# A change to a kernel

A Trainium2 kernel in raw Bass. Each change is traced through the code before it is run; then its result is given, and at the end why.

## The inputs

The reference program's inputs, by name, type and shape:

~~~text
x: float32 [6250, 256]
src: int32 [100000]
dst: int32 [100000]
edge_weight: float32 [100000]
L0_gnn_W: float32 [256, 256]
L0_gnn_b: float32 [256]
L0_mix_Wq: float32 [256, 256]
L0_mix_Wkv: float32 [512, 256]
L0_mix_Wproj: float32 [256, 256]
L0_mix_bproj: float32 [256]
L0_ffn_Wg: float32 [8, 256]
L0_ffn_bg: float32 [8]
L0_ffn_W1: float32 [8, 1024, 256]
L0_ffn_b1: float32 [8, 1024]
L0_ffn_W2: float32 [8, 256, 1024]
L0_ffn_b2: float32 [8, 256]
~~~

## The kernel

This version passes the check below. Parts that the changes do not touch are left out, as marked.

~~~python
import numpy as np
import concourse.bass as bass
from concourse import mybir
from contextlib import ExitStack
F32, F16, I32, U32, U16 = (mybir.dt.float32, mybir.dt.float16, mybir.dt.int32, mybir.dt.uint32, mybir.dt.uint16)
ALU = mybir.AluOpType
ACT = mybir.ActivationFunctionType
AX = mybir.AxisListType
P = 128
N, D = 6250, 256
NT = -(-N // P)
TAIL = N - (NT - 1) * P
NP = NT * P
E = 100000
EF = E // P
ER = E - EF * P
GT, NG = 28, 28
EC = GT * NG
RUN, SC, PC = 8, 32, 4
KG, RPT = SC // RUN, P // RUN
RUNS = (E + NG * NT * (RUN - 1)) // RUN
ETM = (RUNS + NT * (RPT - 1)) // RPT
UG, HG, OG, BG, LEAD = 12, 8, 4, 3, 6
GAIN = 6
ET = -(-ETM // (2 * UG)) * 2 * UG
assert EC > EF and GT * P + NT * (RUN - 1) <= SC * P
NE, H, TOP = 8, 1024, 2
MT = (TOP * N + NE * (P - 1)) // P
HB = H // P
DH = D // P
HEAD = 32
EPS = 1e-5
DEN_MIN = 1e-6
MISC = 3888
REC = 2440
CH = DH * NE * H // 1024
ROW = 2 * D + 2 * NE
class Arena:
    def __init__(self, t, cols):
        self.t, self.at, self.cols = t, 0, cols
    def take(self, n, dt=F32):
        words = n if dt in (F32, I32, U32) else -(-n // 2)
        words += words % 2
        a = self.t[:, self.at:self.at + words]
        self.at += words
        assert self.at <= self.cols, (self.at, self.cols)
        return (a if dt == F32 else a.bitcast(dt))[:, 0:n]
class Core:
    pass
def part_of(at, n):
    return slice(at, at + n) if isinstance(at, int) else bass.ds(at, n)
def matrix(a, n, m):
    return a.rearrange("p (n m) -> p n m", n=n, m=m)
class Chain:
    def __init__(self, e, sem):
        self.e, self.sem, self.n, self.k = e, sem, 0, 0
    def enter(self, i, per):
        self.before = self.n + self.k
        self.n, self.k, self.per = self.before + i * per, 0, per
    def leave(self, trips):
        assert self.k == self.per, (self.k, self.per)
        self.n, self.k = self.before + trips * self.per, 0
    def add(self, ins):
        self.k += 1
        ins.then_inc(self.sem, 1)
    def sync(self):
        self.e.wait_ge(self.sem, self.n + self.k)
    def link(self, ins):
        self.add(ins)
        self.sync()
def build(nc, A, out):
    ctx = ExitStack()
    with ctx:
        c = Core()
        c.sem = nc.alloc_semaphore
        sb = lambda name, n, dt=F32: ctx.enter_context(nc.sbuf_tensor(name, [P, n], dt))
        c.acc = sb("acc", NT * D)
        c.big = sb("big", 4 * 8192)
        c.rec = sb("rec", REC, I32)
        c.pos = sb("pos", ET, I32)
        c.misc = sb("misc", MISC)
        k = Arena(sb("consts", 656), 656)
        c.ident = k.take(P)
        c.ident16 = k.take(P, F16)
        c.before = k.take(P, F16)
        c.column = k.take(P)
        c.idx = [k.take(UG, I32) for _ in range(2)]
        c.valid = k.take(1)
        c.column16 = k.take(P, F16)
# ... lines 90 to 93 left out
        ps = ctx.enter_context(nc.psum_tensor("ps", [P, 8 * 512], F32))
        c.bank = [ps[:, 512 * i:512 * i + 512] for i in range(8)]
        c.wide = [ps[:, 1024 * i:1024 * i + 1024] for i in range(4)]
        wide16 = c.big[:, :].bitcast(F16)
# ... lines 98 to 101 left out
        dram = lambda name, shape, dt=F32: nc.dram_tensor(name, shape, dt).ap()
# ... lines 103 to 116 left out
    def __init__(self, j, u, more=True):
        self.j, self.u, self.i, self.more = j, u, j * 4 + u, more
        self.fresh = isinstance(j, int) and j == 0
    def next(self):
        return Turn(self.j + self.u // 3, (self.u + 1) % 4)
def fours(e, steps, body):
    assert steps % 4 == 0
    for u in range(4):
        body(Turn(0, u))
    with e.Fori(1, steps // 4 - 1) as j:
        for u in range(4):
            body(Turn(j, u))
    for u in range(4):
        body(Turn(steps // 4 - 1, u, u < 3))
def rank(nc, c, A):
# ... lines 132 to 159 left out
    masks = [ring.take(SC * GT, U16) for _ in range(2)]
    assert ring.at <= NT * EC // 2 and cleared < NT
    pairs = pieces.bitcast(I32)[:, :, :, 0]
    prod32 = [p.bitcast(I32) for p in prod]
# ... lines 164 to 170 left out
    most2, clamp, s_f, both = (big.take(4) for _ in range(4))
# ... lines 172 to 187 left out
    prefix = [c.wide[u] for u in (1, 2, 0)]
    firsts, begins, diffs = c.bank[4][:, 0:NG], c.bank[4][:, 64:65], c.bank[4][:, 128:128 + NG]
    sort_ps = [c.bank[u][:, 0:PC * SC] for u in range(2)]
    tr_ps = [c.bank[4 + u][:, 0:D] for u in range(2)]
    z_ps = [c.bank[6 + u][:, 0:D] for u in range(2)]
    dest_at = matrix(c.bank[6][:, 0:2 * NG * KG], NG * KG, 2)
    Z = NT // (NG // 4)
    SHARE = ((0, 1), (2, 3), (4, 5), (6,))
    def passed(e, sem, s, m):
        if not (s.fresh and m < 2):
            e.wait_ge(sem, s.j * Z + (m if m == 0 else m - 1))
    def stored(e, sems, s, m):
        if m >= 2:
            e.wait_ge(sems[m % 2], 64 * s.j + 16 * (m // 2) if m % 2 == 0 else 48 * s.j + 16 * (m // 2))
        elif not s.fresh:
            e.wait_ge(sems[m], 16 * (4 - m) * s.j)
    S = lambda name: c.sem("rank_" + name)
# ... lines 205 to 222 left out
    KR = SC * P // RUN
    with nc.Block(no_gpsimd_drain=True) as block:
# ... lines 225 to 244 left out
            def store(s):
                for m in SHARE[s.u]:
                    e.wait_ge(s_xt, s.j * Z + m + 1)
                    e.dma_start(c.xT_d[bass.ds((s.j * Z + m) * P, P), :].rearrange("p (h n) -> p h n", h=DH),
                                xT[m % 2]).then_inc(s_xs[m % 2], 16)
                for m in SHARE[s.u]:
                    e.wait_ge(s_zo, s.j * Z + m + 1)
                    e.dma_start(c.z_d[bass.ds((s.j * Z + m) * P, P), :], zo[m % 2]).then_inc(s_zs[m % 2], 16)
# ... lines 253 to 293 left out
            def indicate(n):
                if n >= 2:
                    e.wait_ge(s_dest, n - 1)
                e.tensor_scalar(ind[n % 2], kio, first_run[:, n:n + 1], None, ALU.is_ge).then_inc(s_ind, 1)
# ... lines 298 to 307 left out
            def scatter(s):
                e.wait_ge(s_what, s.i + 1)
                for n in range(KG):
                    k = s.i * KG + n
                    e.indirect_dma_start(out=c.rec_d, out_offset=bass.IndirectOffsetOnAxis(ap=to[:, k:k + 1], axis=0),
                                         in_=what[s.u][:, n * RUN * PC:(n + 1) * RUN * PC],
                                         in_offset=None).then_inc(s_sc[s.u], 16)
# ... lines 315 to 319 left out
        def _(e):
# ... lines 321 to 344 left out
            e.wait_ge(s_mt, 1)
            v.link(e.tensor_reduce(clamp[0:2, 0:1], c.bank[7][0:2, 0:P], AX.X, ALU.max))
            v.link(e.tensor_scalar(clamp[0:2, 0:1], clamp[0:2, 0:1], 2.0 ** -60, 2.0 ** 60, ALU.max, ALU.min))
            v.link(e.tensor_scalar(bits[0:2, 0:1], clamp[0:2, 0:1].bitcast(I32), 0x7F800000, None, ALU.bitwise_and))
# ... lines 349 to 352 left out
            e.wait_ge(s_mb, 1)
            v.add(e.tensor_copy(c.gscale, c.bank[7][:, 256:258]))
            v.link(e.tensor_copy(both, c.bank[7][:, 256:260]))
            e.tensor_tensor(c.gain, both[:, 2:3], both[:, 3:4], ALU.mult).then_inc(s_scale, 1)
            e.wait_ge(s_cnt, 1)
# ... lines 358 to 437 left out
            def column(s):
                across = lambda a: a.rearrange("p (n a) -> p n a", a=1)
                e.tensor_tensor(col_hot[s.u % 2], one(col_no).to_broadcast([P, GT, SC]),
                                across(col16[:, part_of(s.i * GT, GT)]).to_broadcast([P, GT, SC]), ALU.is_equal).then_inc(s_col, 1)
# ... lines 442 to 490 left out
            def norm(s, m):
                passed(e, s_tr, s, m)
                at = s.j * Z + m
                e.activation(xn[m % 2], c.acc3[:, part_of(at, 1), :], ACT.Identity, bias=c.nbias[:, part_of(at, 1)],
                             scale=c.rstd[:, part_of(at, 1)]).then_inc(s_xn, 1)
            def turned(s, m):
                e.wait_ge(s_tr, s.j * Z + m + 1)
                passed(e, s_z, s, m)
                stored(e, s_xs, s, m)
                e.copy(xT[m % 2], matrix(tr_ps[m % 2], DH, P)).then_inc(s_xt, 1)
            def high(s, m):
                e.wait_ge(s_z, s.j * Z + m + 1)
                stored(e, s_zs, s, m)
                e.activation(zo[m % 2][:, 0:D], z_ps[m % 2], ACT.Copy, scale=c.gscale[:, 1:2]).then_inc(s_zh, 1)
            for m in SHARE[0]:
                norm(Turn(0, 0), m)
            def mask(s):
                e.wait_ge(s_col, s.i + 1)
                if not (s.fresh and s.u < 2):
                    e.wait_ge(s_prod, s.i - 1)
                e.activation(matrix(masks[s.u % 2], GT, SC), col_hot[s.u % 2], ACT.Copy, scale=65535.0).then_inc(s_mask, 1)
# ... lines 512 to 514 left out
            def evict(s):
                e.wait_ge(s_sorted, s.i + 1)
                if not s.fresh:
                    e.wait_ge(s_sc[s.u], 16 * KG * s.j)
                e.copy(what[s.u].rearrange("p (c k) -> p c k", k=PC),
                       matrix(sort_ps[s.u % 2], PC, SC).rearrange("p k c -> p c k")).then_inc(s_what, 1)
            def sorting(s):
                for m in SHARE[s.u]:
                    turned(s, m)
                for m in SHARE[s.u]:
                    high(s, m)
                if s.more:
                    n = s.next()
                    for m in SHARE[n.u]:
                        norm(n, m)
                    mask(n)
                evict(s)
            fours(e, NG, sorting)
        @block.tensor
        def _(e):
# ... lines 535 to 546 left out
            e.wait_ge(s_max, 2)
            e.transpose(c.bank[7][0:2, 0:P], most2[:, 0:2], c.ident).then_inc(s_mt, 1)
            e.wait_ge(s_mr, 1)
            e.matmul(c.bank[7][:, 256:260], ones_row[0:2, :], both[0:2, :], start=True, stop=True).then_inc(s_mb, 1)
            e.wait_ge(s_runs, 1)
            e.matmul(firsts, before_f, fresh_runs, start=True, stop=True)
# ... lines 553 to 555 left out
            def turn(s, m):
                e.wait_ge(s_xn, s.j * Z + m + 1)
                passed(e, s_xt, s, m)
                for h in range(DH):
                    l = e.transpose(tr_ps[m % 2][:, h * P:h * P + P], xn[m % 2][:, h * P:h * P + P], c.ident)
                l.then_inc(s_tr, 1)
            def z(s, m):
                e.wait_ge(s_xt, s.j * Z + m + 1)
                passed(e, s_zo, s, m)
                for h in range(DH):
                    l = e.matmul(z_ps[m % 2], xT[m % 2][:, h, :], wz[:, h, :], start=h == 0, stop=h == DH - 1)
                l.then_inc(s_z, 1)
            def places(b):
                if b >= 3:
                    e.wait_ge(s_pos, b - 2)
                for x, y in cols:
                    e.matmul(prefix[b % 3][:, x:y], c.before, onehot[:, b, x:y], start=True, stop=False)
                for part in (lo16, hi16):
                    for x, y in cols:
                        l = e.matmul(prefix[b % 3][:, x:y], pick1[:, b, :], part[:, x:y], start=False, stop=part is hi16)
                l.then_inc(s_pre, 1)
            def reach(g):
                e.wait_ge(s_ind, g + 1)
                for n in range(KG):
                    l = e.matmul(dest_at[:, g * KG + n, :], ind[g % 2][:, n * P:n * P + P], dd16[:, g, :], start=True, stop=True)
                l.then_inc(s_dest, 1)
# ... lines 582 to 594 left out
            def gather(s):
                u = s.u % 2
                e.wait_ge(s_prod, s.i + 1)
                e.wait_ge(s_hots, s.i + 1)
                if not (s.fresh and s.u < 2):
                    e.wait_ge(s_what, s.i - 1)
                for n in range(GT):
                    l = e.matmul(matrix(sort_ps[u], PC, SC), slot_hot[u][:, :, n], prod[u][:, n, :, :],
                                 start=n == 0, stop=n == GT - 1)
                l.then_inc(s_sorted, 1)
            def sorting(s):
                for m in SHARE[s.u]:
                    turn(s, m)
                for m in SHARE[s.u]:
                    z(s, m)
                gather(s)
            fours(e, NG, sorting)
class Step:
    def __init__(self, j, u, more=True):
        self.j, self.u, self.more, self.i = j, u, more, j * 2 + u
        self.zero = isinstance(j, int) and j == u == 0
        self.fresh = isinstance(j, int) and j == 0
    def next(self):
        return Step(self.j + self.u, 1 - self.u)
    def later(self, n):
        return Step(self.j + n // 2, self.u, self.more)
    def prev(self):
        return Step(self.j - 1 + self.u, 1 - self.u)
def paired(e, steps, body, chain=None, per=0):
    assert steps % 2
    body(Step(0, 0))
    body(Step(0, 1))
    with e.Fori(1, steps // 2) as j:
        if chain:
            chain.enter(j - 1, 2 * per)
        for u in range(2):
            body(Step(j, u))
    if chain:
        chain.leave(steps // 2 - 1)
    body(Step(steps // 2, 0, False))
def edges(c):
    return matrix(c.rec[:, 0:2 * ET].bitcast(F16), ET, 4)
def collect(nc, c):
    misc = Arena(c.big, 32768)
    TR = -(-ET // P)
    loaded = [misc.take(P * PC, F16) for _ in range(TR)]
    q_i, dst_i = (misc.take(ET, I32) for _ in range(2))
    parts = [c.bank[k][:, :].bitcast(F16)[:, 0:ET] for k in range(PC)]
    S = lambda name: c.sem("collect_" + name)
    s_load, s_blk, s_tr, s_v, s_q, s_w = map(S, ("load", "blk", "tr", "vector", "q", "w"))
# ... lines 645 to 647 left out
        def _(e):
            for r in range(TR):
                k = min(P, ET - r * P)
                e.dma_start(loaded[r][0:k, :], c.rec_d[r * P * RPT:(r * P + k) * RPT, :].rearrange(
                    "(t s) w -> t (s w)", s=RPT)).then_inc(s_load, 16)
            e.dma_start(c.pos[0:1, :], c.blk_d).then_inc(s_blk, 16)
            e.wait_ge(s_blk, 16)
        @block.tensor
        def _(e):
            e.wait_ge(s_load, 16 * TR)
            for k in (1, 0, 2, 3):
                for r in range(TR):
                    n = min(P, ET - r * P)
                    l = e.transpose(parts[k][:, r * P:r * P + n], matrix(loaded[r], P, PC)[0:n, :, k], c.ident16[0:n, 0:n])
                l.then_inc(s_tr, 1)
        @block.scalar
        def _(e):
            e.wait_ge(s_tr, 1)
            e.copy(q_i, parts[1]).then_inc(s_q, 1)
            for k in (2, 3):
                e.wait_ge(s_tr, k + 1)
                e.copy(marks[:, :, k], parts[k]).then_inc(s_w, 1)
        @block.vector
        def _(e):
            v = Chain(e, s_v)
            e.wait_ge(s_q, 1)
            v.add(e.tensor_scalar(dst_i, q_i, 7, None, ALU.logical_shift_right))
            v.link(e.tensor_scalar(q_i, q_i, P - 1, None, ALU.bitwise_and))
            e.wait_ge(s_tr, 2)
            v.add(e.scalar_tensor_tensor(out=marks.bitcast(U16)[:, :, 0], in0=parts[0], scalar=4.0, in1=dst_i,
                                         op0=ALU.mult, op1=ALU.add))
            v.add(e.tensor_copy(marks[:, :, 1], q_i))
            e.wait_ge(s_w, 2)
            v.sync()
def graph(nc, c, A):
    misc, more = Arena(c.misc, MISC), Arena(c.rec, REC)
    more.t = c.rec[:, :].bitcast(F32)
    more.at = 2 * ET
    rows = [misc.take(2 * D, F16) for _ in range(UG)]
    near = [matrix(misc.take(UG * 3), UG, 3) for _ in range(2)]
    hot = [matrix((misc if k < 5 else more).take(2 * P, F16), 2, P) for k in range(HG)]
    same = [(more if k else misc).take(P, F16) for k in range(OG)]
    marks = edges(c)
    CW, CN = 512, 32
    big = Arena(c.big, CN * CW)
    raw1 = c.big[:, CN * CW:2 * CN * CW]
    staged = [raw1[:, (CN - 4 + u) * CW:(CN - 3 + u) * CW] for u in range(4)]
    staged_last = [c.rec[:, u * CW:(u + 1) * CW].bitcast(F32) for u in (0, 1, 2, 0)]
    raw2 = [big.take(CW) for _ in range(4)]
    wq, wk, wv, wp = (matrix(big.take(DH * D), DH, D) for _ in range(4))
    xT = [matrix(big.take(D), DH, P) for _ in range(4)]
    turned = [big.take(D) for _ in range(2)]
    ex = [big.take(D) for _ in range(2)]
    kf, qf = [big.take(D) for _ in range(2)], [matrix(big.take(D), DH, P) for _ in range(2)]
    vo = [matrix(big.take(DH * (P + 1)), DH, P + 1) for _ in range(2)]
    sums = matrix(big.take(DH * (P + 4)), DH, P + 4)
    heads, head = big.take(P), big.take(4)
    den, a = big.take(NE), big.take(D)
    aT = matrix(big.take(D), DH, P)
    bias, added, ones, zeros = big.take(D), big.take(D), big.take(P), big.take(D + 4)
    most, biases = big.take(2 * CN), big.take(NE * HB)
    most2, clamp, s_f, both = (big.take(4) for _ in range(4))
    bits = big.take(2, I32)
    flat = {k: A[k].rearrange("p a b -> p (a b)") for k in ("w1T", "w2T")}
    turns, LOOPS, B0, L0, L1 = ET // UG, ET // (2 * UG), 13, 27, 32
    tiles_of = lambda at: min(2 * UG, ETM - at * 2 * UG)
    assert UG < tiles_of(LOOPS - 1)
    M2, M9, LAST = 8, 16, 25
    assert 4 * B0 >= NT + 3 and 4 * (L0 - B0) >= NT + 5 and L1 + 5 <= LOOPS and 24 * L1 >= 3 * CW // 2
    out_ps = [c.bank[k][:, 0:D] for k in range(BG)]
    ctx_ps, tr_ps = matrix(c.bank[3][:, 0:DH * (P + 1)], DH, P + 1), c.bank[3][:, 0:D]
    k_ps, q_ps = [c.bank[4 + u][:, 0:D] for u in range(2)], [matrix(c.bank[4 + u][:, 0:D], DH, P) for u in range(2)]
    v_ps, pj_ps = c.bank[6][:, 0:D], c.bank[7][:, 0:D]
    nd_ps = matrix(c.bank[6][:, 0:DH * (P + 4)], DH, P + 4)
    most_ps, bias_ps = c.bank[5], c.bank[7][:, 0:D]
    S = lambda name: c.sem("graph_" + name)
    s_near, s_idx, s_g, s_same, s_hot = map(S, ("near", "idx", "gpsimd", "same", "hot"))
    s_row, s_mm, s_add = ([S(f"{name}{k}") for k in range(UG)] for name in ("row", "mm", "add"))
    s_w, s_w2, s_ones, s_v, s_b1, s_bias, s_added = map(S, ("weights", "weights2", "ones", "vector", "b1", "bias", "added"))
    s_x = [S(f"x{k}") for k in range(4)]
    s_k, s_kr, s_ke, s_kf, s_vz, s_vo, s_vend, s_ctx, s_bd = map(S, (
        "k", "k_relu", "k_exp", "kf", "vz", "vo", "vend", "ctx", "sums"))
    s_q, s_qr, s_qe, s_qf = map(S, ("q", "q_relu", "q_exp", "qf"))
    s_nd, s_den, s_inv, s_at, s_tr, s_aT, s_pj, s_mix = map(S, ("nd", "den", "inverse", "at", "tr", "aT", "pj", "mix"))
    s_raw1, s_raw2, s_red = [S(f"raw1_{k}") for k in range(4)], [S(f"raw2_{k}") for k in range(4)], S("reduced")
    s_staged, s_last = [S(f"staged{k}") for k in range(4)], [S(f"last{k}") for k in range(3)]
    s_bmax, s_mt, s_mr, s_mb, s_scale, s_hi, s_lo = map(S, ("most", "most_t", "most_r", "most_b", "scale", "hi", "lo"))
    idx = c.idx
    first = lambda q: isinstance(q, int) and q == 0
    def live(s):
        return not isinstance(s, int) or 0 <= s < NT
    def wait(e, sem, n):
        if not (isinstance(n, int) and n <= 0):
            e.wait_ge(sem, n)
    def loops(e, body):
        for at, end in ((0, 1), (1, M2), (M2, B0 - 1), (B0 - 1, B0), (B0, B0 + 1), (B0 + 1, M9), (M9, LAST), (LAST, LAST + 1),
                        (LAST + 1, L0), (L0, L0 + 4), (L0 + 4, L1), (L1, L1 + 3), (L1 + 3, L1 + 4), (L1 + 4, LOOPS - 1),
                        (LOOPS - 1, LOOPS)):
            if end - at == 1:
                body(at, at)
            else:
                with e.Fori(at, end) as j:
                    body(j, at)
    def weight(layer, n, m):
        if layer == 0:
            return c.w1[n][:, part_of(m * CW, CW)]
        return c.w2_parts[:, part_of(m * (CW // D), CW // D), n, :]
    def unsplit(layer, at, h, u, m):
        if layer == 0:
            return raw1[:, part_of(m * CW, CW)]
        n = 2 * h + u
        return matrix(staged_last[n - 4] if at == L1 + 3 and n >= 4 else staged[n % 4], CW // D, D)
    with nc.Block(no_gpsimd_drain=True) as block:
        @block.sync
        def _(e):
            e.dma_start(wk, A["kv_wT"][:, :, 0:D]).then_inc(s_w, 16)
            e.dma_start(wv, A["kv_wT"][:, :, D:2 * D]).then_inc(s_w, 16)
            e.dma_start(bias[0:1, :], A["proj_b"]).then_inc(s_w, 16)
            e.dma_start(bias[1:2, :], A["gnn_b"]).then_inc(s_w, 16)
            def block_of_x(s, u):
                e.dma_start(xT[u], c.xT_d[part_of(s * P, P), :].rearrange("p (h n) -> p h n", h=DH)).then_inc(s_x[u], 16)
            def w1_chunk(m, u, free):
                if free:
                    e.wait_ge(s_red, m - 3)
                e.dma_start(raw1[:, part_of(m * CW, CW)], flat["w1T"][:, part_of(m * CW, CW)]).then_inc(s_raw1[u], 16)
            def w2_chunk(m, u):
                e.wait_ge(s_red, CN + m - 3)
                e.dma_start(raw2[u], flat["w2T"][:, part_of(m * CW, CW)]).then_inc(s_raw2[u], 16)
            for u in range(4):
# ... lines 777 to 810 left out
            def stage(m, to, sem):
                e.dma_start(to, flat["w2T"][:, part_of(m * CW, CW)]).then_inc(sem, 16)
# ... lines 813 to 820 left out
            for u in range(4):
                if u == 3:
                    e.wait_ge(s_lo, 2 * CN - 3)
                stage(CN - 4 + u, staged_last[u], s_last[u % 3])
        def gather(e, q, u, tiles=UG):
            for k in range(tiles):
                if k == 0:
                    e.wait_ge(s_idx, q + 1)
                if not first(q):
                    e.wait_ge(s_mm[k], q)
                e.indirect_dma_start(out=rows[k], out_offset=None, in_=c.z_d,
                                     in_offset=bass.IndirectOffsetOnAxis(ap=idx[u][:, k:k + 1], axis=0)).then_inc(s_row[k], 16)
        @block.gpsimd
        def _(e):
            for q in range(turns - 1):
                gather(e, q, q % 2)
            gather(e, turns - 1, 1, tiles_of(LOOPS - 1) - UG)
        @block.scalar
        def _(e):
            def fetch(q, u):
                if not first(q) and not (isinstance(q, int) and q == 1):
                    e.wait_ge(s_mm[UG - 1], q - 1)
                e.copy(idx[u], marks.bitcast(U16)[:, part_of(q * UG, UG), 0]).then_inc(s_idx, 1)
                e.copy(near[u], marks[:, part_of(q * UG, UG), 1:4]).then_inc(s_near, 1)
            def weigh(j, t):
                n = j * (2 * UG) + t
                wait(e, s_same, n + 1)
                k, q = (t - HG) % UG, j * 2 + (t - HG) // UG
                wait(e, s_mm[k], q + 1)
                for half in range(2):
                    e.activation(hot[t % HG][:, half, :], same[t % OG], ACT.Copy,
                                 scale=near[t // UG][:, t % UG, 1 + half:2 + half]).then_inc(s_hot, 1)
            def features(h, k, s):
                u = 1 - h % 2
# ... lines 855 to 857 left out
                if k == 3 and live(s - 1):
                    e.wait_ge(s_kr, s)
                    wait(e, s_kf, s - 2)
                    e.activation(ex[u], turned[u], ACT.Exp, scale=-1.0).then_inc(s_ke, 1)
                if k == 4 and live(s - 1):
                    o = vo[u]
                    e.wait_ge(s_vz, s)
                    wait(e, s_ctx, s - 2)
                    if isinstance(s, int) and s == NT:
                        for m in range(DH):
# ... lines 868 to 871 left out
            def attention(h, k, b):
# ... lines 873 to 884 left out
                if k == 4 and live(b - 3):
                    e.wait_ge(s_tr, b - 2)
                    wait(e, s_pj, b - 3)
                    e.copy(aT, matrix(tr_ps, DH, P)).then_inc(s_aT, 1)
            def weights(j, at, h, k, layer, base):
# ... lines 890 to 903 left out
            def turn(j, at):
                for t in range(tiles_of(at)):
                    h, k = t // 6, t % 6
                    if at < B0:
# ... lines 908 to 912 left out
                    elif L1 <= at < L1 + 4:
                        weights(j, at, h, k, 1, L1)
                    if t % UG == 6:
                        if t // UG == 0:
                            fetch(j * 2 + 1, 1)
                        elif at < LOOPS - 1:
                            fetch(j * 2 + 2, 0)
                    weigh(j, t)
# ... lines 921 to 923 left out
        def compare(e, j, t):
            wait(e, s_hot, 2 * (j * (2 * UG) + t - OG + 1))
            e.tensor_scalar(same[t % OG], c.column16, near[t // UG % 2][:, t % UG, 0:1], None, ALU.is_equal).then_inc(s_same, 1)
        @block.vector
        def _(e):
# ... lines 929 to 938 left out
            def features(h, k, s):
                u = 1 - h % 2
                if k == 3 and live(s - 1):
                    e.wait_ge(s_ke, s)
                    wait(e, s_ctx, s - 2)
                    e.scalar_tensor_tensor(out=kf[u], in0=k_ps[u], scalar=1.0, in1=ex[u],
                                           op0=ALU.add, op1=ALU.max).then_inc(s_kf, 1)
# ... lines 946 to 952 left out
            def attention(h, k, b):
                u = 1 - h % 2
                if k == 3 and live(b - 1):
                    e.wait_ge(s_qe, b)
                    wait(e, s_nd, b - 2)
                    e.scalar_tensor_tensor(out=qf[u], in0=q_ps[u], scalar=1.0, in1=matrix(ex[u], DH, P),
                                           op0=ALU.add, op1=ALU.max).then_inc(s_qf, 1)
                if k == 1 and live(b - 2):
                    e.wait_ge(s_nd, b - 1)
                    wait(e, s_tr, b - 2)
                    e.tensor_scalar(matrix(den, DH, 4), nd_ps[:, :, P:P + 4], DEN_MIN, None, ALU.max).then_inc(s_den, 1)
                    e.wait_ge(s_den, b - 1)
# ... lines 965 to 970 left out
            def add_bias(s):
                rows_of = c.acc3[:, part_of(s, 1), :]
                if isinstance(s, int) and s == 0:
                    e.wait_ge(s_bias, 2)
                e.tensor_tensor(rows_of, rows_of, added.rearrange("p (a d) -> p a d", a=1), ALU.add).then_inc(s_added, 1)
                e.wait_ge(s_added, s + 1)
            def add_mix(b):
                e.wait_ge(s_pj, b + 1)
                rows_of = c.acc3[:, part_of(b, 1), :]
                e.tensor_tensor(rows_of, rows_of, pj_ps.rearrange("p (a d) -> p a d", a=1), ALU.add).then_inc(s_mix, 1)
                e.wait_ge(s_mix, b + 1)
            def most_of(j, at, h, k):
                if k == 4:
                    m = j * 4 + h
                    if at < M2:
                        e.wait_ge(s_raw1[h], 16 * (j + 1))
                        part = raw1[:, part_of(m * CW, CW)]
                    else:
                        e.wait_ge(s_raw2[h], 16 * (j - M2 + 1))
                        part = raw2[h]
                    e.tensor_reduce(most[:, part_of(m, 1)], part, AX.X, ALU.max, apply_absolute_value=True).then_inc(s_red, 1)
# ... lines 992 to 995 left out
                    v.add(e.tensor_reduce(most2[:, 0:1], most[:, 0:CN], AX.X, ALU.max))
                    v.add(e.tensor_reduce(most2[:, 1:2], most[:, CN:2 * CN], AX.X, ALU.max))
                    v.link(e.tensor_reduce(clamp[:, 2:3], biases, AX.X, ALU.max, apply_absolute_value=True))
                    e.tensor_tensor(most2[:, 0:1], most2[:, 0:1], clamp[:, 2:3], ALU.max).then_inc(s_bmax, 1)
                if k == 5 and h == 2:
                    e.wait_ge(s_mt, 1)
                    v.link(e.tensor_reduce(clamp[0:2, 0:1], most_ps[0:2, 0:P], AX.X, ALU.max))
                    v.link(e.tensor_scalar(clamp[0:2, 0:1], clamp[0:2, 0:1], 2.0 ** -60, 2.0 ** 60, ALU.max, ALU.min))
                    v.link(e.tensor_scalar(bits[0:2, 0:1], clamp[0:2, 0:1].bitcast(I32), 0x7F800000, None, ALU.bitwise_and))
                    v.add(e.tensor_scalar(s_f[0:2, 0:1].bitcast(I32), bits[0:2, 0:1], -1.0, 257.0 * 2 ** 23, ALU.mult, ALU.add))
                    v.link(e.tensor_scalar(s_f[0:2, 1:2].bitcast(I32), bits[0:2, 0:1], 3.0 * 2 ** 23, None, ALU.subtract))
                    v.add(e.tensor_scalar(both[0:2, 0:2], c.ident[0:2, 0:2], s_f[0:2, 0:1], None, ALU.mult))
                    e.tensor_scalar(both[0:2, 2:4], c.ident[0:2, 0:2], s_f[0:2, 1:2], None, ALU.mult).then_inc(s_mr, 1)
                if k == 5 and h == 3:
                    e.wait_ge(s_mb, 1)
                    v.link(e.tensor_copy(c.scale, most_ps[:, 256:258]))
                    v.link(e.tensor_copy(c.descale, most_ps[:, 258:260]))
                    v.link(e.tensor_tensor(c.descale[:, 1:2], c.descale[:, 0:1], c.descale[:, 1:2], ALU.mult))
                    e.nop().then_inc(s_scale, 1)
            def weights(j, at, h, k, layer, base):
                if k in (2, 5):
                    u = k // 5
                    m = (j - base) * 8 + 2 * h + u
                    e.wait_ge(s_hi, m + 1 + CN * layer)
                    e.scalar_tensor_tensor(out=weight(layer, 1, m), in0=unsplit(layer, at, h, u, m), scalar=c.scale[:, layer:layer + 1],
                                           in1=weight(layer, 0, m), op0=ALU.mult, op1=ALU.subtract).then_inc(s_lo, 1)
            def turn(j, at):
                _, starts = nc.values_load_multi_w_load_instructions(
                    c.pos[0:1, part_of(j * (2 * UG), 2 * UG)], engines=[mybir.EngineType.DVE], min_val=0, max_val=(NT - 1) * D,
                    skip_runtime_bounds_check_because="a count of at most NT - 1 ends, times D")
                for t in range(tiles_of(at)):
                    q, k, n = j * 2 + t // UG, t % UG, t + LEAD
                    h, x = t // 6, t % 6
                    s, b = j * 4 + h, (j - B0) * 4 + h
                    if n == UG or n == 2 * UG and at < LOOPS - 1:
                        e.wait_ge(s_near, j * 2 + n // UG + 1)
                    if n < tiles_of(at) or at < LOOPS - 1:
                        compare(e, j, n)
                    if at < B0:
                        features(h, x, s)
                    elif at < L0:
                        attention(h, x, b)
                        if at == LAST:
                            scales(h, x)
                    elif at < L0 + 4:
                        weights(j, at, h, x, 0, L0)
                    elif L1 <= at < L1 + 4:
                        weights(j, at, h, x, 1, L1)
                    if at < M9:
                        most_of(j, at, h, x)
                    rows_of = c.acc[:, bass.ds(starts[t], D)]
                    if k:
                        e.wait_ge(s_add[k - 1], q + 1)
                    elif not first(q):
                        e.wait_ge(s_add[UG - 1], q)
                    if at < B0 and x == 5 and live(s):
                        add_bias(s)
                    if B0 <= at < L0 and x == 0 and live(b - 4):
                        add_mix(b - 4)
                    e.wait_ge(s_mm[k], q + 1)
                    e.scalar_tensor_tensor(out=rows_of, in0=out_ps[t % BG], scalar=c.gain, in1=rows_of,
                                           op0=ALU.mult, op1=ALU.add).then_inc(s_add[k], 1)
            e.wait_ge(s_bias, 1)
            e.tensor_copy(added, bias_ps).then_inc(s_bias, 1)
            e.wait_ge(s_near, 1)
            for n in range(LEAD):
                compare(e, 0, n)
            loops(e, turn)
        @block.tensor
        def _(e):
            def features(j, h, k, s):
                if k == 0 and live(s - 2):
                    e.wait_ge(s_kf, s - 1)
                    e.wait_ge(s_vo, s - 1)
                    for m in range(DH):
                        l = e.matmul(ctx_ps[:, m, :], kf[h % 2][:, m * P:m * P + P], vo[h % 2][:, m, :], start=False, stop=False)
                    l.then_inc(s_ctx, 1)
                    if isinstance(s, int) and s - 2 == NT - 1:
                        e.matmul(ctx_ps, zeros[:, 0:P], matrix(zeros[:, 0:DH * (P + 1)], DH, P + 1), start=False, stop=True).then_inc(s_ctx, 1)
                if k == 1 and live(s):
                    e.wait_ge(s_x[h], 16 * (j + 1))
                    wait(e, s_kf, s - 1)
                    for x in range(DH):
                        l = e.matmul(k_ps[h % 2], xT[h][:, x, :], wk[:, x, :], start=x == 0, stop=x == 1)
                    l.then_inc(s_k, 1)
                if k == 3 and live(s):
                    wait(e, s_vo, s)
                    for x in range(DH):
                        l = e.matmul(v_ps, xT[h][:, x, :], wv[:, x, :], start=x == 0, stop=x == 1)
                    l.then_inc(s_vz, 1)
            def attention(j, h, k, b):
                if k == 0 and live(b - 2):
                    if isinstance(b, int) and b == 2:
                        e.wait_ge(s_bd, 1)
                    e.wait_ge(s_qf, b - 1)
                    wait(e, s_at, b - 2)
                    for m in range(DH):
                        l = e.matmul(nd_ps[:, m, :], qf[h % 2][:, m, :], sums[:, m, :], start=True, stop=True)
                    l.then_inc(s_nd, 1)
                if k == 1 and live(b):
                    e.wait_ge(s_x[h], 16 * (j - B0 + NT // 4 + (2 if h == 0 else 1)))
                    if isinstance(b, int) and b == 0:
                        e.wait_ge(s_w2, 32)
                    if isinstance(b, int) and b < 2:
                        e.wait_ge(s_kf, NT)
                    else:
                        e.wait_ge(s_qf, b - 1)
                    for m in range(DH):
                        for x in range(DH):
                            l = e.matmul(q_ps[h % 2][:, m, :], wq[:, x, m * P:m * P + P], xT[h][:, x, :], start=x == 0, stop=x == 1)
                    l.then_inc(s_q, 1)
                if k == 3 and live(b - 2):
                    e.wait_ge(s_at, b - 1)
                    wait(e, s_aT, b - 2)
                    for m in range(DH):
                        l = e.transpose(tr_ps[:, m * P:m * P + P], a[:, m * P:m * P + P], c.ident)
                    l.then_inc(s_tr, 1)
                if k == 5 and live(b - 3):
                    e.wait_ge(s_aT, b - 2)
                    wait(e, s_mix, b - 3)
                    for m in range(DH):
                        l = e.matmul(pj_ps, aT[:, m, :], wp[:, m, :], start=m == 0, stop=m == DH - 1)
                    l.then_inc(s_pj, 1)
            def scales(h, k):
                if k == 3 and h == 2:
                    e.wait_ge(s_bmax, 1)
                    e.transpose(most_ps[0:2, 0:P], most2[:, 0:2], c.ident).then_inc(s_mt, 1)
                if k == 3 and h == 3:
                    e.wait_ge(s_mr, 1)
                    e.matmul(most_ps[:, 256:260], ones[0:2, :], both[0:2, :], start=True, stop=True).then_inc(s_mb, 1)
            def product(j, t):
                q, k = j * 2 + t // UG, t % UG
                e.wait_ge(s_hot, 2 * (j * 2 * UG + t + 1))
                e.wait_ge(s_row[k], 16 * (q + 1))
                wait(e, s_add[(k - BG) % UG], j * 2 + (t - BG) // UG + 1)
                o, w = out_ps[t % BG], hot[t % HG]
                e.matmul(o, w[:, 0, :], rows[k][:, 0:D], start=True, stop=False)
                e.matmul(o, w[:, 0, :], rows[k][:, D:2 * D], start=False, stop=False)
                e.matmul(o, w[:, 1, :], rows[k][:, 0:D], start=False, stop=True).then_inc(s_mm[k], 1)
            def turn(j, at):
                for t in range(tiles_of(at)):
                    h = t // 6
                    if at < B0:
                        features(j, h, t % 6, j * 4 + h)
                    elif at < L0:
                        attention(j, h, t % 6, (j - B0) * 4 + h)
                        if at == LAST:
                            scales(h, t % 6)
                    product(j, t)
            e.wait_ge(s_ones, 4)
            e.wait_ge(s_w, 16 * 4)
            e.matmul(bias_ps, ones[0:2, :], bias[0:2, :], start=True, stop=True).then_inc(s_bias, 1)
            e.matmul(ctx_ps, zeros[:, 0:P], matrix(zeros[:, 0:DH * (P + 1)], DH, P + 1), start=True, stop=False)
            loops(e, turn)
def route(nc, c, A):
    misc, more, pos = Arena(c.misc, MISC), Arena(c.rec, REC), Arena(c.pos, ET)
    more.t = c.rec[:, :].bitcast(F32)
    pos.t = c.pos[:, :].bitcast(F32)
    c.prob = [pos.take(NT) for _ in range(TOP)]
    c.slot = [pos.take(NT, I32) for _ in range(TOP)]
    c.expert = pos.take(MT, I32)
    c.token = pos.take(MT, I32)
    c.share = matrix(more.take(NT * NE), NT, NE)
    st = matrix(more.take(NT * 6), NT, 6)
    mean, var, std, rstd = (more.take(NT) for _ in range(4))
    scores = matrix(more.take(NT * NE), NT, NE)
    shared = more.at
    wg = matrix(more.take(DH * NE), DH, NE)
    wg16 = matrix(more.take(DH * 2 * NE, F16), DH, 2 * NE)
    bg, ones = more.take(NE), more.take(P)
    XB, TB, GB, LIFT = 3, 4, 7, 2048.0
    xn = [misc.take(D) for _ in range(XB)]
    xT = [matrix(misc.take(2 * D, F16), 2 * DH, P) for _ in range(2)]
    tok = [misc.take(ROW, F16) for _ in range(TB)]
    S = lambda name: c.sem("route_" + name)
    s_blank, s_acc, s_dump = map(S, ("blank", "acc", "dump"))
    s_w, s_v, s_var, s_std, s_ones, s_xn, s_tr, s_xt, s_gate, s_hi, s_lo = map(S, (
        "weights", "vector", "var", "std", "ones", "xn", "tr", "xt", "gate", "hi", "lo"))
    s_score, s_half, s_wh, s_wl = S("score"), S("half"), S("gate_hi"), S("gate_lo")
    s_st = [S(f"store{k}") for k in range(TB)]
    tr_ps = [matrix(c.bank[4 + u][:, 0:D].bitcast(F16), 2 * DH, P) for u in range(2)]
    g_ps = [matrix(c.bank[u][:, 0:GB * 2 * NE], GB, 2 * NE) for u in range(2)]
    bg_ps = c.bank[2][:, 0:NE]
    with nc.Block(no_gpsimd_drain=True) as block:
        @block.sync
        def _(e):
            e.dma_start(wg, A["gate_wT"]).then_inc(s_w, 16)
            e.dma_start(bg[0:1, :], A["gate_b"]).then_inc(s_w, 16)
            e.wait_ge(s_blank, TB)
            for i in range(NT):
                rows = P if i < NT - 1 else TAIL
                e.dma_start(c.out[i * P:i * P + rows, :], c.acc[0:rows, i * D:i * D + D]).then_inc(s_acc, 16)
                e.wait_ge(s_lo, i + 1)
                e.dma_start(c.tok_d[i * P:i * P + P, :], tok[i % TB].bitcast(F32)).then_inc(s_st[i % TB], 16)
# ... lines 1190 to 1200 left out
            def measure(i):
                v.add(e.bn_stats(st[:, i:i + 1, :], c.acc3[:, i:i + 1, :]))
            def settle(g):
                part = slice(g * GB, g * GB + GB)
                m, x, q = mean[:, part], var[:, part], st[:, part, :]
                v.sync()
                v.add(e.tensor_tensor(m, q[:, :, 1], q[:, :, 4], ALU.add))
                v.link(e.tensor_tensor(x, q[:, :, 1], q[:, :, 4], ALU.subtract))
                v.add(e.tensor_tensor(q[:, :, 0], q[:, :, 2], q[:, :, 5], ALU.add))
                v.link(e.tensor_tensor(x, x, x, ALU.mult))
                v.add(e.tensor_scalar(m, m, 0.5, None, ALU.mult))
                v.link(e.tensor_scalar(x, x, 0.25, EPS, ALU.mult, ALU.add))
                e.scalar_tensor_tensor(out=x, in0=q[:, :, 0], scalar=1.0 / D, in1=x, op0=ALU.mult, op1=ALU.add).then_inc(s_var, 1)
            def invert(g):
                part = slice(g * GB, g * GB + GB)
                e.wait_ge(s_std, g + 1)
                v.link(e.reciprocal(rstd[:, part], std[:, part]))
            def norm(i):
                if i >= XB:
                    e.wait_ge(s_lo, i - XB + 1)
                e.tensor_scalar(xn[i % XB], c.acc3[:, i:i + 1, :], mean[:, i:i + 1], rstd[:, i:i + 1],
                                ALU.subtract, ALU.mult).then_inc(s_xn, 1)
            def score(g):
                e.wait_ge(s_gate, g * GB + GB)
                e.tensor_scalar(scores[:, g * GB:g * GB + GB, :], g_ps[g % 2][:, :, NE:2 * NE], 1.0 / LIFT, None,
                                ALU.mult).then_inc(s_half, 1)
                e.wait_ge(s_half, g + 1)
                e.tensor_tensor(scores[:, g * GB:g * GB + GB, :], g_ps[g % 2][:, :, 0:NE], scores[:, g * GB:g * GB + GB, :],
                                ALU.add).then_inc(s_score, 1)
# ... lines 1230 to 1247 left out
        def _(e):
            for i in range(NT):
                e.wait_ge(s_hi, i + 1)
                e.tensor_tensor(tok[i % TB][:, D:2 * D], xn[i % XB], tok[i % TB][:, 0:D], ALU.subtract).then_inc(s_lo, 1)
        @block.scalar
        def _(e):
            def deviation(g):
                e.wait_ge(s_var, g + 1)
                e.activation(std[:, g * GB:g * GB + GB], var[:, g * GB:g * GB + GB], ACT.Sqrt).then_inc(s_std, 1)
            def high(i):
                e.wait_ge(s_xn, i + 1)
                if i >= TB:
                    e.wait_ge(s_st[i % TB], 16 * (i // TB))
                    e.wait_ge(s_tr, i - TB + 1)
                e.copy(tok[i % TB][:, 0:D], xn[i % XB]).then_inc(s_hi, 1)
            def turned_copy(i):
                e.wait_ge(s_tr, i + 1)
                if i >= 2:
                    e.wait_ge(s_gate, i - 1)
                e.copy(xT[i % 2], tr_ps[i % 2]).then_inc(s_xt, 1)
# ... lines 1268 to 1279 left out
            def turn(i):
                e.wait_ge(s_lo, i + 1)
                if i >= 2:
                    e.wait_ge(s_xt, i - 1)
                for h in range(2 * DH):
                    l = e.transpose(tr_ps[i % 2][:, h, :], tok[i % TB][:, h * P:h * P + P], c.ident16)
                l.then_inc(s_tr, 1)
            def gate(i):
                g, n = i // GB, i % GB
                e.wait_ge(s_xt, i + 1)
                if n == 0 and g >= 2:
                    e.wait_ge(s_score, g - 1)
                o = g_ps[g % 2][:, n, :]
                for h in range(DH):
                    e.matmul(o, xT[i % 2][:, h, :], wg16[:, h, :], start=h == 0, stop=False)
                for h in range(DH):
                    l = e.matmul(o[:, 0:NE], xT[i % 2][:, DH + h, :], wg16[:, h, 0:NE], start=False, stop=h == DH - 1)
                l.then_inc(s_gate, 1)
# ... lines 1298 to 1312 left out
    slots, after = matrix(misc.take(NE * NT), NE, NT), matrix(misc.take(NE * NT), NE, NT)
# ... lines 1314 to 1323 left out
    lead = more.take(NT)
    above, sums = matrix(c.bank[0][:, 0:NE * NT], NE, NT), matrix(c.bank[1][:, 0:NE * NT], NE, NT)
    flat = lambda a: a.rearrange("p a b -> p (a b)")
    turned = lambda a: a.rearrange("p a b -> p b a")
# ... lines 1328 to 1332 left out
        def _(e):
            e.wait_ge(s_share, 1)
            e.dma_start(c.tok_d[0:NP, D:ROW // 2].rearrange("(t p) w -> p t w", p=P),
                        share).then_inc(s_stored, 16)
# ... lines 1337 to 1389 left out
        def _(e):
            e.wait_ge(s_gap, 1)
            e.activation(ex, gap, ACT.Exp).then_inc(s_ex, 1)
        @block.tensor
        def _(e):
            e.wait_ge(s_mask, 1)
            e.wait_ge(s_c, 1)
            e.matmul(flat(above), c.before, flat(mask16), start=True, stop=True)
            e.matmul(flat(sums), ones16, flat(mask16), start=True, stop=True).then_inc(s_cnt, 1)
# ... lines 1399 to 1405 left out
    hot_tile = [matrix(misc.take(7 * MT), 7, MT) for _ in range(2)]
    who = c.bank[2][:, 0:MT]
    some = lambda a, g: a[:, part_of(g, 1), :].rearrange("p a (t b) -> p (a t) b", b=1)
    s_n, s_rows, s_tiles = map(S, ("number", "rows", "tiles"))
# ... lines 1410 to 1413 left out
        def _(e):
            e.wait_ge(s_stored, 16)
# ... lines 1416 to 1422 left out
            def numbers(g):
                for k in range(TOP):
                    e.wait_ge(s_tiles, g * TOP + k + 1)
                    e.tensor_tensor(hot_tile[k], hot_tile[k], some(matrix(number, NT // 7, 7), g).to_broadcast([P, 7, MT]),
                                    ALU.mult).then_inc(s_number, 1)
# ... lines 1428 to 1440 left out
            def hots(g, first=False):
                for k in range(TOP):
                    if not first:
                        e.wait_ge(s_used[k], g)
                    e.tensor_tensor(hot_tile[k], c.column[:, 0:MT].rearrange("p (a t) -> p a t", a=1).to_broadcast([P, 7, MT]),
                                    some(tile_f[k], g).to_broadcast([P, 7, MT]), ALU.is_equal).then_inc(s_tiles, 1)
                    e.tensor_tensor(hot_row[k], c.column.rearrange("p (a t) -> p a t", a=1).to_broadcast([P, 7, P]),
                                    some(row_f[k], g).to_broadcast([P, 7, P]), ALU.is_equal).then_inc(s_rows, 1)
# ... lines 1449 to 1460 left out
            def sums(g, start=False, stop=False):
                for k in range(TOP):
                    e.wait_ge(s_rows, g * TOP + k + 1)
                    e.wait_ge(s_number, g * TOP + k + 1)
                    for n in range(7):
                        l = e.matmul(who, hot_row[k][:, n, :], hot_tile[k][:, n, :], start=start and k == n == 0,
                                     stop=stop and k == TOP - 1 and n == 6)
                    l.then_inc(s_used[k], 1)
# ... lines 1469 to 1472 left out
def experts(nc, c, A):
# ... lines 1474 to 1485 left out
    S = lambda name: c.sem("experts_" + name)
    s_b, s_bias, s_bx, s_tr, s_xt, s_h, s_relu, s_high, s_low, s_out, s_y2, s_y = map(S, (
        "b1", "bias", "b1_x", "tr", "xt", "h", "relu", "high", "low", "out", "y2", "y"))
    AHEAD, LAG = 6, HB + HB // 2
    s_xs, s_ys, s_t, s_p, s_wt, s_b2 = [S("xs0"), S("xs1")], [S("ystore0"), S("ystore1")], S("sum"), S("shares"), S("weight"), S("b2")
    tr_ps = [matrix(c.bank[u][:, 0:D].bitcast(F16), 2 * DH, P) for u in range(2)]
    h_ps = [matrix(c.wide[1 + u], HB, P) for u in range(2)]
    y_ps = [c.bank[6], c.bank[7]]
    half = HB // 2
    w1h, w1l = c.w1
    KNOWN = 8
    def known(e, kind, i):
        _, x = nc.values_load_multi_w_load_instructions(
            c.expert[0:1, i:min(i + KNOWN, MT)], engines=[kind], min_val=0, max_val=NE - 1,
            skip_runtime_bounds_check_because="a count of at most NE - 1 ends")
        return x
    def turn(e, i):
        u = i % 2
        e.wait_ge(s_xs[u], 16 * (i // 2 + 1))
        if i >= 2:
            e.wait_ge(s_xt, i - 1)
        for n in range(2 * DH):
            l = e.transpose(tr_ps[u][:, n, :], xs[u][:, n * P:n * P + P], c.ident16)
        l.then_inc(s_tr, 1)
# ... lines 1510 to 1552 left out
    def result(e, i):
        u = i % 2
        e.wait_ge(s_t, i + 1)
        if i >= 2:
            e.wait_ge(s_ys[u], 16 * (i // 2))
        e.activation(y[u], y2[u], ACT.Copy, scale=weight[i % 4]).then_inc(s_y, 1)
    def total(e, i, x):
        u = i % 2
        e.wait_ge(s_out, i + 1)
        if i >= 2:
            e.wait_ge(s_y, i - 1)
        e.scalar_tensor_tensor(out=y2[u], in0=y_ps[u][:, D:2 * D], scalar=c.descale[:, 1:2], in1=b2[:, bass.ds(x * D, D)],
                               op0=ALU.mult, op1=ALU.add).then_inc(s_y2, 1)
        e.wait_ge(s_y2, i + 1)
        e.scalar_tensor_tensor(out=y2[u], in0=y_ps[u][:, 0:D], scalar=c.descale[:, 1:2], in1=y2[u],
                               op0=ALU.mult, op1=ALU.add).then_inc(s_t, 1)
    with nc.Block(no_gpsimd_drain=True) as block:
        @block.sync
        def _(e):
            e.dma_start(b1, A["b1T"]).then_inc(s_b, 16)
            e.dma_start(b2, A["b2"].rearrange("(a e) d -> a (e d)", a=1).to_broadcast([P, NE * D])).then_inc(s_b2, 16)
            e.wait_ge(s_b2, 16)
        @block.gpsimd
        def _(e):
            def gather(s):
                if not s.fresh:
                    e.wait_ge(s_tr, s.i - 1)
                    e.wait_ge(s_p, s.i - 1)
                e.indirect_dma_start(out=xs[s.u].bitcast(F32), out_offset=None, in_=c.tok_d,
                                     in_offset=bass.IndirectOffsetOnAxis(ap=c.token[:, s.i:s.i + 1], axis=0)).then_inc(s_xs[s.u], 16)
            def scatter(s):
                e.wait_ge(s_y, s.i + 1)
                if not s.zero:
                    e.wait_ge(s_ys[1 - s.u], 16 * (s.j + s.u))
                e.indirect_dma_start(out=c.out, out_offset=bass.IndirectOffsetOnAxis(ap=c.token[:, s.i:s.i + 1], axis=0),
                                     in_=y[s.u], in_offset=None, compute_op=ALU.add,
                                     bounds_check=N - 1, oob_is_err=False).then_inc(s_ys[s.u], 16)
# ... lines 1590 to 1602 left out
            def step(i):
                u = i % 2
                e.wait_ge(s_tr, i + 1)
                if i >= 2:
                    e.wait_ge(s_h, 2 * i - 2)
                e.copy(xT[u], tr_ps[u]).then_inc(s_xt, 1)
                e.copy(shares[u], xs[u][:, 2 * D:ROW].bitcast(F32)).then_inc(s_p, 1)
# ... lines 1610 to 1622 left out
            def split(i, n):
                u = i % 2
                e.wait_ge(s_relu, 2 * i + 1 + n)
                if i >= 2 and n == 0:
                    e.wait_ge(s_out, i - 1)
                part = slice(n * half, (n + 1) * half)
                e.tensor_copy(high[u][:, part, :], hidden[:, part, :]).then_inc(s_high, 1)
                e.wait_ge(s_high, 2 * i + 1 + n)
                e.tensor_tensor(low[u][:, part, :], hidden[:, part, :], high[u][:, part, :], ALU.subtract).then_inc(s_low, 1)
# ... lines 1632 to 1657 left out
_INS = ["x", "src", "dst", "edge_weight", "gnn_wT", "gnn_b", "q_wT", "kv_wT", "proj_wT", "proj_b",
        "gate_wT", "gate_b", "w1T", "b1T", "w2T", "b2"]
def kernel(**inputs):
# ... lines 1661 to 1677 left out
    for name in _INS:
        arrays["in_" + name] = _np.ascontiguousarray(lay[name])
        args[name] = nc.dram_tensor("in_" + name, lay[name].shape, _mybir.dt.from_np(lay[name].dtype),
                                    kind="ExternalInput").ap()
    out = nc.dram_tensor("out0", (N, D), F32, kind="ExternalOutput").ap()
# ... lines 1683 to 1685 left out
~~~

## The check

Each version is built for the chip and then run in the instruction-level simulator with its race detector on. The run must end, and the outputs must be finite and agree with the reference within bounds. A version can fail by a data race, a semaphore race, a deadlock, NaN or inf, wrong values, a read of memory that it has not written, or a refusal by the build. The simulator fills memory that was never written with NaN and refuses most reads of bytes that still belong to an earlier tile. The race detector takes semaphore waits and drains, with what follows from them, as order. Queue order serves between TensorE's matmuls and transposes, except in the row-tile case below; on another engine it does not order a compute instruction's write after an earlier compute instruction's read, whatever the distance. It also counts as data races, when nothing orders them, two engines on one PSUM bank and 32-partition quadrant, reads included; two matmuls from different row tiles of one tiling mode into one bank and quadrant; and two Pool instructions in which different Q7 cores both read or both write the same 16 partitions, the cores being counted from each operand's start partition. A wait on an engine's compute instruction covers its earlier compute instructions. Most reads of SBUF or PSUM bytes last written under another tensor's name are refused, padding included.

## Change 1, to the kernel above

~~~diff
--- before.py
+++ after.py
@@ -20,7 +20,7 @@
 KG, RPT = SC // RUN, P // RUN
 RUNS = (E + NG * NT * (RUN - 1)) // RUN
 ETM = (RUNS + NT * (RPT - 1)) // RPT
-UG, HG, OG, BG, LEAD = 12, 8, 4, 3, 6
+UG, HG, OG, BG, LEAD = 12, 8, 4, 6, 6
 GAIN = 6
 ET = -(-ETM // (2 * UG)) * 2 * UG
 assert EC > EF and GT * P + NT * (RUN - 1) <= SC * P
@@ -714,7 +714,7 @@
     assert UG < tiles_of(LOOPS - 1)
     M2, M9, LAST = 8, 16, 25
     assert 4 * B0 >= NT + 3 and 4 * (L0 - B0) >= NT + 5 and L1 + 5 <= LOOPS and 24 * L1 >= 3 * CW // 2
-    out_ps = [c.bank[k][:, 0:D] for k in range(BG)]
+    out_ps = [c.bank[k // 2][:, k % 2 * D:k % 2 * D + D] for k in range(BG)]
     ctx_ps, tr_ps = matrix(c.bank[3][:, 0:DH * (P + 1)], DH, P + 1), c.bank[3][:, 0:D]
     k_ps, q_ps = [c.bank[4 + u][:, 0:D] for u in range(2)], [matrix(c.bank[4 + u][:, 0:D], DH, P) for u in range(2)]
     v_ps, pj_ps = c.bank[6][:, 0:D], c.bank[7][:, 0:D]
~~~

### Trace

1. Hunk one sets `BG` from 3 to 6, while `UG`, `HG`, `OG` and `LEAD` keep 12, 8, 4 and 6. It touches `out_ps[t % BG]` on TensorE and VectorE, and the wait on `s_add[(k - BG) % UG]` in `product`. Hunk two makes `out_ps[k]` the half `k % 2` of bank `k // 2`: 0 and 1 are bank 0 columns 0:256 and 256:512, 2 and 3 are bank 1, 4 and 5 are bank 2.

2. Legality: D = 256 fp32 is 1024 bytes, so two halves fill the 2048-byte bank exactly and no matmul crosses a bank. Banks 3 to 7 hold `ctx_ps`, `k_ps`, `v_ps`, `pj_ps` and `most_ps` as before. SBUF allocations do not change. A full turn has 24 tiles and 24 % 6 = 0, so the rotation stays aligned between turns.

3. Does the reuse wait name the right add? The line is `wait(e, s_add[(k - BG) % UG], j * 2 + (t - BG) // UG + 1)`. At j=0, t=0 to 5 the value is 0 + (-1) + 1 = 0, which is skipped. At t=6 it is `s_add[0]` >= 1, the add of tile 0. At j=5, t=2 it is `s_add[8]` >= 10, which is tile 20 of turn 4. In the last partial turn the same formula points six tiles back. The same half is therefore never overwritten before its own add, and the counts are reachable, so no deadlock shows.

4. Do the accumulation flags damage the neighbour half? Tile 1's first matmul has `start=True` and clears written bits over all of bank 0. The Trainium skill's PSUM page states that only bits are cleared, not data. Tile 0's three matmuls come earlier in TensorE order, and matmuls complete in program order, so its group is closed and its sum remains. Only one group is open in a bank at a time. No wrong value comes from the flags.

5. Can VectorE read one half while TensorE writes the other? VectorE at tile 0 runs `e.wait_ge(s_mm[k], q + 1)`, then `scalar_tensor_tensor` with `in0=out_ps[0]`, bank 0 columns 0:256, all 128 partitions, and increments `s_add[0]`. TensorE goes on to tile 1 and writes `out_ps[1]`, bank 0 columns 256:512, all partitions. Its `s_add` wait is skipped (step 3).

6. The other waits before tile 1's matmuls might carry the order. `s_hot` >= 4 follows ScalarE's weighing of tile 1, which follows `compare` 1. That compare is in the prologue, `for n in range(LEAD)`, ahead of any add. `s_row[1]` >= 16 is a first gather, with no `s_mm` wait at q=0. `features` with k=1 waits `s_x[0]` >= 16, with `s_kf` skipped at s=0. None follows add 0.

7. A middle trip, j=5, t=9: TensorE waits for the add of tile 3 and for `s_hot`. Tile 9's compare is issued by VectorE at its tile 3, before that tile's add, so it covers only adds through tile 2. Tile 9 is `out_ps[3]`, bank 1 upper half; tile 8 is `out_ps[2]`, bank 1 lower half. `features` at t=9 has k=3 and waits `s_vo`, which concerns `vo`, an earlier stage than add 8. The gather behind `s_row[9]` waits for the previous turn's `s_mm[9]`, again older. The read of tile 8 and the write of tile 9 stay unordered.

8. With BG = 3 each tile had its own bank and the wait on tile t-3 covered that bank's only reader. Now the wait on tile t-6 covers the same half, but the other half's reader is tile t-1 for odd t. For even t the other half was last read at tile t-5; tile t's `s_add` wait covers only add t-6. At t=6, add 1 is the previous reader of bank 0 columns 256:512 and may also be pending, so even tiles such as this one conflict as well.

9. Disjoint columns do not help. The Trainium skill's PSUM page says two engines in the same bank and 32-partition quadrant collide even at disjoint columns, and the check counts this as a data race. The parts of `features` and `attention` left out on ScalarE and VectorE cannot add a TensorE wait, since TensorE's `features` and `product` are printed in full.

10. Ranking: the bank conflict between tile 0's add and tile 1's matmuls is met first, in the first turn of `graph`, and recurs nearly every tile. No deadlock, space refusal or semaphore fault was found, and the same-half data order is sound. The forecast is a data race on PSUM bank 0.

Verdict before the run: it fails with a data race (chance of passing: 3 in 100).

### Result

The version failed with a data race.

~~~text
PsumBankConflict: PSUM bank conflict (core 0): DVE READ(ps) and the earlier PE WRITE(ps) both use PSUM bank 0, partitions 0-31, and nothing orders them: the earlier instruction is PE instruction #1537 and engine DVE is only synchronized with PE instructions through #1532.
Prior Instruction I-15643 :  PE Matmult out=[dt.float32@ps_set+256:[[4096, 128], [1, 256]]] in=[dt.float16@misc_set+512:[[7776, 128], [1, 256]], dt.float16@misc_set+6672:[[7776, 128], [1, 128]]] start_tensor_calc=False stop_tensor_calc=True tile_size=(128, 128) tile_position=(0, 0)  update:S[graph_mm1]++1
Current Instruction I-10130 : DVE TensorScalarPtr out=[dt.float32@acc_set:R[DVE_tmp_10128][[12544, 128], [1, 256]]] in=[dt.float32@ps_set:[[4096, 128], [1, 256]], dt.float32@consts_set+476:[[656, 128], [1, 1]], dt.float32@acc_set:R[DVE_tmp_10128][[12544, 128], [1, 256]]] op0=AluOpType.mult reverse0=False op1=AluOpType.add reverse1=False apply_transpose=False is_tensor_scalar_addr=False is_scalar_tensor_tensor=True is_tensor_tensor_scan=False negate_second_output=False  update:S[graph_add0]++1
~~~

## Why change 1 failed

Another version passed the same check. Against the failing version:

~~~diff
--- before.py
+++ after.py
@@ -711,7 +711,7 @@
     flat = {k: A[k].rearrange("p a b -> p (a b)") for k in ("w1T", "w2T")}
     turns, LOOPS, B0, L0, L1 = ET // UG, ET // (2 * UG), 13, 27, 32
     tiles_of = lambda at: min(2 * UG, ETM - at * 2 * UG)
-    assert UG < tiles_of(LOOPS - 1)
+    assert UG < tiles_of(LOOPS - 1) and ETM % 2 == 0
     M2, M9, LAST = 8, 16, 25
     assert 4 * B0 >= NT + 3 and 4 * (L0 - B0) >= NT + 5 and L1 + 5 <= LOOPS and 24 * L1 >= 3 * CW // 2
     out_ps = [c.bank[k // 2][:, k % 2 * D:k % 2 * D + D] for k in range(BG)]
@@ -1052,7 +1052,8 @@
                         add_bias(s)
                     if B0 <= at < L0 and x == 0 and live(b - 4):
                         add_mix(b - 4)
-                    e.wait_ge(s_mm[k], q + 1)
+                    if t % 2 == 0:
+                        e.wait_ge(s_mm[k + 1], q + 1)
                     e.scalar_tensor_tensor(out=rows_of, in0=out_ps[t % BG], scalar=c.gain, in1=rows_of,
                                            op0=ALU.mult, op1=ALU.add).then_inc(s_add[k], 1)
             e.wait_ge(s_bias, 1)
@@ -1127,7 +1128,8 @@
                 q, k = j * 2 + t // UG, t % UG
                 e.wait_ge(s_hot, 2 * (j * 2 * UG + t + 1))
                 e.wait_ge(s_row[k], 16 * (q + 1))
-                wait(e, s_add[(k - BG) % UG], j * 2 + (t - BG) // UG + 1)
+                if t % 2 == 0:
+                    wait(e, s_add[(k - BG + 1) % UG], j * 2 + (t - BG + 1) // UG + 1)
                 o, w = out_ps[t % BG], hot[t % HG]
                 e.matmul(o, w[:, 0, :], rows[k][:, 0:D], start=True, stop=False)
                 e.matmul(o, w[:, 0, :], rows[k][:, D:2 * D], start=False, stop=False)
~~~

The message comes from the code's own bank layout. `out_ps = [c.bank[k // 2][:, k % 2 * D:k % 2 * D + D] ...]` puts tiles 0 and 1 in bank 0. Of the tiles' matmuls, VectorE waits only for tile 0's, with `s_mm[0]` >= 1, before adding tile 0. TensorE's `s_add` wait is skipped for tiles 0 to 5, so tile 1's matmuls can run during that add. The named matmul updates `graph_mm1` and writes `ps_set+256`; the named read updates `graph_add0` and reads `ps_set` from its start. PE #1532 fits tile 0's last matmul: two `k_ps` matmuls follow, then three for tile 1, ending at #1537.

The deciding rule, from the skill's PSUM page and the check, is that two engines may not use one bank and quadrant together, disjoint columns included. With BG = 3 each tile owned its bank, and the wait on add t-3 covered its reader.

The repair works in pairs. At even t VectorE waits `s_mm[k + 1]`, so both halves are written before either is read. TensorE waits for add t-5, so both halves are read before either is rewritten. ETM comes to 902, and the new assert keeps every pair complete. This is real order, not a silenced check.

A chip would be exposed: that page measured PSUM_COLLISION and wrong reads for such overlaps. This kernel on a chip is not run.

The trace in hindsight. The forecast was right. Step 5 decided it, step 6 closed the alternative orders, and the message names exactly that pair, tile 0's add and tile 1's last matmul. Step 3's counts recompute: `s_add[8]` >= 10 at j=5, t=2. Step 8's second conflict, tile 6 against add 1, holds in the printed waits but the message does not name it; the passing version closes it by waiting for add t-5 at even t. Step 7's remark that `s_vo` is "an earlier stage than add 8" rests on left-out lines of ScalarE's `features`, so its middle trip stays unproven; the first trip does not need it. Step 9 excludes direct TensorE waits only, not order carried through ScalarE.

To carry over. When accumulator slots are packed two to a PSUM bank, check every wait against the other slot's reader and writer on the other engine too; a wait that protects only the same columns leaves the bank open.
